# A change to a kernel

A Trainium2 kernel in raw Bass. Each change is traced through the code before it is run; then its result is given, and at the end why.

## The inputs

The reference program's inputs, by name, type and shape:

~~~text
L0_attn_a_x: float32 [8, 512, 128]
L0_attn_a_W_K: float32 [16, 64, 128]
L0_attn_a_W_Q: float32 [16, 64, 128]
L0_attn_a_W_V: float32 [16, 64, 128]
L0_attn_a_W_O: float32 [128, 1024]
L0_attn_b_attn_norm_w: float32 [128]
L0_attn_b_Wq: float32 [128, 1024]
L0_attn_b_Wk: float32 [128, 1024]
L0_attn_b_Wv: float32 [128, 1024]
L0_attn_b_Wo: float32 [1024, 128]
L0_attn_b_attn_out_norm_w: float32 [128]
L0_attn_b_mlp_norm_w: float32 [128]
L0_attn_b_Wgate: float32 [128, 512]
L0_attn_b_Wup: float32 [128, 512]
L0_attn_b_Wdown: float32 [512, 128]
L0_ffn_gamma: float32 [128]
L0_ffn_beta: float32 [128]
L0_ffn_Wr: float32 [128, 8]
L0_ffn_br: float32 [8]
L0_ffn_W1: float32 [8, 128, 512]
L0_ffn_b1: float32 [8, 512]
L0_ffn_W2: float32 [8, 512, 128]
L0_ffn_b2: float32 [8, 128]
~~~

## The kernel

This version passes the check below. Parts that the changes do not touch are left out, as marked.

~~~python
import concourse.bass as bass
from concourse import mybir
from contextlib import ExitStack, contextmanager
f32 = mybir.dt.float32
bf16 = mybir.dt.bfloat16
f32r = mybir.dt.float32r
u32 = mybir.dt.uint32
i32 = mybir.dt.int32
ALU = mybir.AluOpType
ACT = mybir.ActivationFunctionType
AX = mybir.AxisListType
P = 128
B, T, D = 8, 512, 128
NT = T // P
EPS = 1e-5
START = 8
# ... lines 17 to 20 left out
HB, DB = 8, 128
INTER = 512
E, F = 8, 512
FC = F // P
TOP = 2
BLK = 256
BT = BLK // P
MAX_BLOCKS = B * T // BLK
W = D + 2
REGION = B * T + BLK
def build_hybrid(nc, x, W_K, W_Q, W_V, W_O, attn_norm_w, Wq, Wk, Wv, Wo, out_norm_w, mlp_norm_w,
                 Wgate, Wup, Wdown, gamma, beta, Wr, br, W1, b1, W2, b2, out):
    root = ExitStack()
    with root:
        def sb(name, shape, dt=f32, at=root):
            return at.enter_context(nc.sbuf_tensor(name, shape, dt))
        def sem(name, at=root):
            if at is root:
                return at.enter_context(nc.semaphore(name))
            handle = nc.alloc_semaphore(name=name)
            at.semaphores.append(handle)
            return handle
# ... lines 43 to 52 left out
        bank = [root.enter_context(nc.psum_tensor(f"bank{k}", [P, 512], f32)) for k in range(8)]
# ... lines 54 to 56 left out
        WVO_hi, WVO_lo = sb("WVO_hi", [P, HB, DB + D], f32r), sb("WVO_lo", [P, HB, DB + D], f32r)
# ... lines 58 to 77 left out
        fill = sb("fill", [P, BT, W])
        blocks = sb("blocks", [P, E], i32)
        fill_at = sb("fill_at", [P, E], i32)
        region_at = sb("region_at", [P, E])
        full_blocks = sb("full_blocks", [P, MAX_BLOCKS])
        run_bf = sb("run_bf", [P, E], bf16)
        ones_bf = sb("ones_bf", [P, P], bf16)
# ... lines 85 to 93 left out
        ones = sb("ones", [E, P])
# ... lines 95 to 98 left out
        Wv_sb = z_sb[:, 3 * HB:4 * HB, :].rearrange("p h v -> p (h v)")
# ... lines 100 to 110 left out
        class Startup:
            CONSTS = 21
            BANKS = (4, 5, 6, 7, 2, 3, 2, 3)
# ... lines 114 to 384 left out
        def begin(eng, *semaphores):
            for s in semaphores:
                eng.sem_inc(s, START)
# ... lines 388 to 392 left out
        PRIMED = 16
        def prime(pool, *semaphores):
            for s in semaphores:
                col = primed[0]
                primed[0] += 1
                pool.dma_start(spare[:, col:col + 1], z_sb[0:1, B * NT, col:col + 1]).then_inc(s, PRIMED)
            for s in semaphores:
                pool.wait_ge(s, PRIMED)
# ... lines 401 to 565 left out
        class Folding:
# ... lines 567 to 576 left out
                self.c_done, self.c_ready, self.csum_done = sem("c_done", at), sem("c_ready", at), sem("csum_done", at)
                self.b2_c_ready, self.const_ready = sem("b2_c_ready", at), sem("const_ready", at)
# ... lines 579 to 583 left out
                self.Wv_hi_ready, self.low = sem("Wv_hi_ready", at), sem("fold_low", at)
                self.vo_product, self.vo_copied = sem("fold_vo_product", at), sem("fold_vo_copied", at)
                self.VO_hi_ready = sem("fold_VO_hi_ready", at)
            def pe_first(self, pe):
                pe.wait_ge(s_lin, 48)
                for job, src in enumerate((Wq_sb, Wq_sb, Wk_sb, Wk_sb)):
                    for m in range(4):
                        mm = nc.tensor.transpose(self.bankT[job][:, m * P:(m + 1) * P],
                                                 src[:, 4 * (job % 2) + m, :], ident[:, :])
                    mm.then_inc(self.product, 1)
            def pe_second(self, pe):
                pe.wait_ge(self.copied, 4)
                for k in range(2):
                    for m in range(4):
                        h = 4 * k + m
                        mm = nc.tensor.matmul(self.bankA[k][:, m * D:(m + 1) * D], self.WqT[:, h, :],
                                              self.WkT[:, h, :], start=True, stop=True)
                    mm.then_inc(self.product, 1)
                for k in range(2):
                    for m in range(4):
                        h = 4 * k + m
# ... lines 605 to 618 stand in the diff
                    for m in range(4):
                        h = 4 * k + m
# ... lines 621 to 635 stand in the diff
                    k = job % 2
                    act.wait_ge(self.product, job + 1)
# ... lines 638 to 640 left out
                nc.scalar.activation(WVO_hi[:, :, 0:DB], Wv_sb.rearrange("p (h v) -> p h v", v=DB),
                                     ACT.Copy).then_inc(self.Wv_hi_ready, 1)
            def act_second(self, act):
# ... lines 644 to 648 left out
                for k in range(2):
                    act.wait_ge(self.vo_product, k + 1)
# ... lines 651 to 656 stand in the diff
                        "p (h e) -> p h e", e=D), ACT.Copy, scale=DB ** 0.5).then_inc(self.VO_hi_ready, 1)
            def dve_early(self, dve):
                nc.vector.memset(self.rb1[:, :, :, :], 0.0).then_inc(self.rb1_clear, 1)
                dve.wait_ge(self.rb1_clear, 1)
                for e in range(E):
                    nc.vector.tensor_scalar(self.rb1[:, e, :, e], b1_col[:, e * FC:(e + 1) * FC], 0.0, None,
                                            ALU.max).then_inc(self.rb1_ready, 1)
            def dve_scale(self, dve):
# ... lines 665 to 670 stand in the diff
                                        ALU.add).then_inc(self.c_ready, 1)
# ... lines 672 to 691 stand in the diff
                                        ALU.add).then_inc(self.const_ready, 1)
                dve.wait_ge(self.const_ready, 1)
# ... lines 694 to 716 stand in the diff
                self.this_to = sb(name + "_x_this_to", [P, BT], at=at)
                self.to = sb(name + "_x_to", [P, BT], i32, at=at)
                self.xbT = sb(name + "_x_xbT", [P, BLK], at=at)
                self.hid = sb(name + "_x_hid", [P, FC, BLK], at=at) if hid is None else hid
                self.yb = sb(name + "_x_yb", [P, BT, D], at=at)
                self.bankX, self.bankH, self.bankY = bank[0], bank[1:1 + FC], bank[1 + FC:1 + FC + BT]
                self.loaded = sem(name + "_x_block_loaded", at)
                self.transposed = sem(name + "_x_block_transposed", at)
                self.xbT_ready = sem(name + "_x_xbT_ready", at)
                self.up_done = [sem(f"{name}_x_up_done{c}", at) for c in range(FC)]
                self.hid_ready = [sem(f"{name}_x_hid_ready{c}", at) for c in range(FC)]
                self.down_done = [sem(f"{name}_x_down_done{t}", at) for t in range(BT)]
                self.y_ready = [sem(f"{name}_x_y_ready{t}", at) for t in range(BT)]
                self.meta_ready = sem(name + "_x_meta_ready", at)
                self.this_to_ready = sem(name + "_x_this_to_ready", at)
                self.second_known = sem(name + "_x_second_known", at)
                self.to_ready = [sem(f"{name}_x_to_ready{t}", at) for t in range(BT)]
# ... lines 734 to 757 stand in the diff
                dve.wait_ge(self.counted, 1)
                nc.vector.tensor_copy(self.counts[:, :], route.bankR[:, 0:E]).then_inc(self.plan_step, 1)
                dve.wait_ge(self.plan_step, 1)
                nc.vector.tensor_tensor(self.fillf[:, :], self.counts[:, :], region_at[:, :],
                                        ALU.add).then_inc(self.plan_step, 1)
                nc.vector.tensor_tensor(self.over[:, :, :],
                                        self.counts[:, :].unsqueeze(2).to_broadcast([P, E, MAX_BLOCKS]),
                                        full_blocks[:, :].unsqueeze(1).to_broadcast([P, E, MAX_BLOCKS]),
                                        ALU.is_gt).then_inc(self.plan_step, 1)
                dve.wait_ge(self.plan_step, 3)
                nc.vector.tensor_copy(fill_at[:, :], self.fillf[:, :]).then_inc(self.plan_ready, 1)
                nc.vector.tensor_reduce(self.nblocks[:, :], self.over[:, :, :], AX.X,
                                        ALU.add).then_inc(self.plan_step, 1)
# ... lines 771 to 806 stand in the diff
                                         start=True, stop=True).then_inc(self.up_done[c], 1)
                    transpose(k + 1, k16 + 16)
                    for t in range(BT):
                        pe.wait_ge(self.y_ready[t], k)
                        for c in range(FC):
                            if t == 0 and c >= FC - 2:
                                pe.wait_ge(self.hid_ready[c], k + 1)
                            elif t == 0 and c == 0:
                                pe.wait_ge(self.hid_ready[1], k + 1)
# ... lines 816 to 837 stand in the diff
                    nc.vector.tensor_copy(self.meta[:, :, :], self.xb[:, :, D:D + 2]).then_inc(self.meta_ready, 1)
                    for c in range(FC):
                        dve.wait_ge(self.up_done[c], k)
# ... lines 841 to 847 stand in the diff
                    dve.wait_ge(self.second_known, k + 1)
                    for t in range(BT):
                        dve.wait_ge(self.to_ready[t], k)
                    nc.vector.tensor_tensor(self.this_to[:, :], self.second[:, :], self.meta[:, :, 0],
                                            ALU.add).then_inc(self.this_to_ready, 1)
                    prepare(k + 1, k16 + 16)
                    dve.wait_ge(self.this_to_ready, k + 1)
                    for t in range(BT):
                        dve.wait_ge(self.stored[t], k16 + (PRIMED - START))
                        nc.vector.tensor_copy(self.to[:, t:t + 1],
                                              self.this_to[:, t:t + 1]).then_inc(self.to_ready[t], 1)
# ... lines 859 to 876 stand in the diff
        with stage(clear=False) as st:
# ... lines 878 to 880 left out
            ahead = Ahead("a", st, LN, x_sb, 1.0, None, split=True, whole=False, bankT=bankQ)
# ... lines 882 to 894 left out
            folding = Folding(st, free, prob[:, 1, :, :].rearrange("p a s -> p (a s)")[:, 0:HB * D]
                              .rearrange("p (h e) -> p h e", e=D))
            experts = Experts("f1", st, hid=prob[:, 0, :, :].rearrange("p a s -> p (a s)")[:, 0:FC * BLK]
# ... lines 898 to 900 left out
            xnT_ready = sem("a_xnT_ready", st)
            q_done, k_done, v_done = sem("a_q_done", st), sem("a_k_done", st), sem("a_v_done", st)
            q_hi_ready, k_hi_ready = sem("a_q_hi_ready", st), sem("a_k_hi_ready", st)
            q_ready, k_ready, v_ready = sem("a_q_ready", st), sem("a_k_ready", st), sem("a_v_ready", st)
            scores_done = sem("a_scores_done", st)
            scores_seen = sem("a_scores_seen", st)
            masked = sem("a_masked", st)
            prob_ready = sem("a_prob_ready", st)
            rinv_ready = sem("a_rinv_ready", st)
            Vs_ready = sem("a_Vs_ready", st)
            z_done, zT_hi_ready, zT_ready = sem("a_z_done", st), sem("a_zT_hi_ready", st), sem("a_zT_ready", st)
            outT_done, outT_ready = sem("a_outT_done", st), sem("a_outT_ready", st)
            row_done = sem("a_row_done", st)
            x_done = sem("a_x_done", st)
# ... lines 915 to 925 left out
            def columns_of(n, which):
                wide = width[tiles_of(n)["big"]]
                return slice(0, wide) if which == "big" else slice(wide, 5 * P)
            ORDER = [("big", 0), ("big", 1), ("small", 0), ("small", 1)]
            AT = {"small": 0, "big": 1}
# ... lines 931 to 937 stand in the diff
                    def project_K(b, u, g):
                        pe.wait_ge(v_ready, START + b * PAIRS + g + 1)
                        matmul3(bankK[:, :], WKT_hi[:, g, :], WKT_lo[:, g, :], ahead.hi[:, u, :],
                                ahead.lo[:, u, :]).then_inc(k_done, 1)
                    def project_V(u, quarter, part):
                        pairs = slice(2 * quarter, 2 * quarter + 2)
                        for t in range(2):
                            tile = slice((2 * part + t) * P, (2 * part + t + 1) * P)
                            mm = matmul3(bankK[:, t * 256:(t + 1) * 256], ahead.hi[:, u, tile], ahead.lo[:, u, tile],
                                         WVT_hi[:, pairs, :], WVT_lo[:, pairs, :])
                        mm.then_inc(v_done, 1)
                    def scores(b, n):
                        g = n // 2
                        for which in ("big", "small"):
# ... lines 952 to 957 left out
                            for left, right in ((K_hi, Q_hi), (K_hi, Q_lo), (K_lo, Q_hi)):
                                for a in range(2):
                                    r = slice(DHA * a, DHA * a + DHA)
                                    mm = nc.tensor.matmul(bankS[which][a][:, 0:width[i]], left[r, g % 2, tile],
# ... lines 962 to 965 left out
                    def PV(b, m):
# ... lines 967 to 973 left out
                        for which in ("big", "small"):
                            for a in range(2):
                                heads = slice(DHA * a, DHA * a + DHA)
                                mm = nc.tensor.matmul(bankZ[heads, 0:width[tiles_of(m)[which]]],
# ... lines 978 to 983 left out
                    def out_of(b, g):
# ... lines 985 to 987 left out
                        for left, right in ((WOT_hi, zT_hi), (WOT_hi, zT_lo), (WOT_lo, zT_hi)):
                            mm = nc.tensor.matmul(bankO[:, :], left[:, g, :], right[:, g % 2, :],
# ... lines 990 to 1072 left out
                    each_row(pe, row)
# ... lines 1074 to 1077 left out
                    out_of(B - 1, PAIRS - 1)
                    turn_back(B - 1)
# ... lines 1080 to 1097 stand in the diff
                    for job in range(4):
                        startup.high(act, job)
                    ahead.act_evacuate(act, 0, 0, xnT_ready)
                    startup.high(act, 4)
                    startup.high(act, 5)
                    def evac_Q(b, g):
                        act.wait_ge(q_done, START + b * PAIRS + g + 1)
# ... lines 1105 to 1121 left out
                    def row(b, u):
# ... lines 1123 to 1161 left out
                    each_row(act, row)
                    evac_z(B - 1, PAIRS - 1)
                    evac_out(B - 1)
                    folding.act_first(act)
# ... lines 1166 to 1176 stand in the diff
                    startup.lower(dve, 0)
                    startup.lower(dve, 1)
# ... lines 1179 to 1181 left out
                    ahead.dve_low(dve, 0, 0, xnT_ready)
# ... lines 1183 to 1208 left out
                    def row(b, u):
# ... lines 1210 to 1261 left out
                    each_row(dve, row)
                    invert(B - 1, HALVES - 1)
                    low_z(B - 1, PAIRS - 2)
                    low_z(B - 1, PAIRS - 1)
                    x_add(B - 1)
# ... lines 1267 to 1286 stand in the diff
                        pool.wait_ge(v_ready, START + b * PAIRS + 2 * quarter + 2)
                        pool.wait_ge(rinv_ready, START + b * HALVES + m + 1)
                        nc.gpsimd.tensor_tensor(
                            Vs[:, m % 4, :, :].rearrange("p t (a d) -> p t a d", a=2),
                            V_sb[:, quarter % 2, small:big + 1:big - small, pair].rearrange("p t (a d) -> p t a d", a=2),
                            rinv[:, m % 4, :, :].unsqueeze(3).to_broadcast([P, 2, 2, DHA]),
                            ALU.mult).then_inc(Vs_ready, 1)
                    def row(b, u):
                        first, last = is_row(b, 0), is_row(b, B - 1)
                        scatter_too = not first and not is_row(b, 1)
                        for n in range(HALVES):
# ... lines 1298 to 1305 left out
                            if scatter_too and n in SCATTER_AT:
                                t, k = divmod(SCATTER_AT.index(n), TOP)
# ... lines 1308 to 1310 left out
                    each_row(pool, row)
                    scale_V(B - 1, HALVES - 1)
# ... lines 1313 to 1323 stand in the diff
            def __init__(self, name, at, ring):
                self.ring = ring
                self.rows = sb(name + "_crows", [P, ring, TOP, NT, D], at=at)
                self.loaded = [sem(f"{name}_rows_loaded{u}", at) for u in range(ring)]
                self.added = sem(name + "_experts_added", at)
                self.all_added = sem(name + "_row_added", at)
                self.of_sp = self.loaded
                self.of_dve = (self.added,)
            def load(self, sp, b, u, of=None):
                if not isinstance(b, int) or b >= self.ring:
                    sp.wait_ge(self.added, START + (b + 1 - self.ring) * TOP * NT)
                for k in range(TOP):
                    first = (b if of is None else of) * T + k * B * T
                    sp.dma_start(self.rows[:, u, k, :, :],
                                 yg[bass.ds(first, T), :].rearrange("(p t) d -> p t d", t=NT)
                                 ).then_inc(self.loaded[u], 16)
# ... lines 1340 to 1352 left out
        def combine_stage():
            with stage() as st:
                RING = 4
                combine = Combine("c", st, RING)
                with nc.Block() as block:
                    @block.sync
                    def _(sp):
# ... lines 1360 to 1366 left out
                    def _(dve):
# ... lines 1368 to 1373 left out
                    def _(act):
# ... lines 1375 to 1704 left out
        def mlp_stage():
            with stage(clear=False) as st:
# ... lines 1707 to 1716 left out
                experts = Experts("f2", st)
# ... lines 1718 to 1720 left out
                xn_ready, turned, xnT_ready = sem("m_xn_ready", st), sem("m_turned", st), sem("m_xnT_ready", st)
                gate_done, up_done = sem("m_gate_done", st), sem("m_up_done", st)
                silu_ready, act_ready = sem("m_silu_ready", st), sem("m_act_ready", st)
                row_done = sem("m_row_done", st)
                x_done = sem("m_x_done", st)
                x_complete = sem("m_x_complete", st)
                def slot_of(b):
                    return b % route.ring
# ... lines 1729 to 1735 stand in the diff
                            for t in range(NT):
                                mm = nc.tensor.transpose(bankT[:, t * P:(t + 1) * P], xn[:, b % 2, t, :], ident[:, :])
                            mm.then_inc(turned, 1)
                        def hidden(b, c):
                            n = b * C + c
                            pe.wait_ge(silu_ready, START + n - 1)
# ... lines 1742 to 1746 left out
                        def down(b):
                            pe.wait_ge(act_ready, START + (b + 1) * C)
                            pe.wait_ge(x_done, START + b - 1)
                            for t in range(NT):
                                for c in range(C):
                                    mm = nc.tensor.matmul(bankD[b % 2][:, t * D:(t + 1) * D],
# ... lines 1753 to 1773 left out
                        route.pe_logits(pe, LAST, slot_of(LAST))
# ... lines 1775 to 1784 stand in the diff
                                act.wait_ge(last_rstd, 1)
# ... lines 1786 to 1788 left out
                            ins.then_inc(xn_ready, 1)
                        def evacuate(b):
                            act.wait_ge(turned, START + b + 1)
# ... lines 1792 to 1815 left out
                                    nc.scalar.activation(warm[:, :], half[:, :], ACT.Silu)
# ... lines 1817 to 1827 stand in the diff
                            if b == LAST:
                                dve.wait_ge(last_sum, 1)
                            nc.vector.tensor_tensor(x_sb[:, b * NT:(b + 1) * NT, :], x_sb[:, b * NT:(b + 1) * NT, :],
                                                    bankD[b % 2][:, :].rearrange("p (t e) -> p t e", e=D),
                                                    ALU.add).then_inc(x_done, 1)
                        def route_stats(b):
                            dve.wait_ge(x_done, START + b + 1)
# ... lines 1835 to 1871 left out
                        route_normalise(LAST)
# ... lines 1873 to 1883 stand in the diff
                        for b in range(1, B):
                            route.norm.pool_power(pool, b - 1, slot_of(b - 1))
                            if b >= 2:
                                route.pool_scatter(pool, b - 2, slot_of(b - 2))
                        route.pool_scatter(pool, LAST - 1, slot_of(LAST - 1), 0, 2)
# ... lines 1889 to 1898 stand in the diff
        combine_stage()
# ... lines 1900 to 1919 left out
~~~

## The check

Each version is built for the chip and then run in the instruction-level simulator with its race detector on. The run must end, and the outputs must be finite and agree with the reference within bounds. A version can fail by a data race, a semaphore race, a deadlock, NaN or inf, wrong values, a read of memory that it has not written, or a refusal by the build. The simulator fills memory that was never written with NaN and refuses most reads of bytes that still belong to an earlier tile. The race detector takes semaphore waits and drains, with what follows from them, as order. Queue order serves between TensorE's matmuls and transposes, except in the row-tile case below; on another engine it does not order a compute instruction's write after an earlier compute instruction's read, whatever the distance. It also counts as data races, when nothing orders them, two engines on one PSUM bank and 32-partition quadrant, reads included; two matmuls from different row tiles of one tiling mode into one bank and quadrant; and two Pool instructions in which different Q7 cores both read or both write the same 16 partitions, the cores being counted from each operand's start partition. A wait on an engine's compute instruction covers its earlier compute instructions. Most reads of SBUF or PSUM bytes last written under another tensor's name are refused, padding included.

## Change 1, to the kernel above

~~~diff
--- before.py
+++ after.py
@@ -605,14 +605,20 @@
                         mm = nc.tensor.transpose(self.bankV[k][:, m * P:(m + 1) * P],
                                                  Wv_sb[:, h * DB:(h + 1) * DB], ident[:, :])
                     mm.then_inc(self.vo_product, 1)
-            def pe_third(self, pe):
+            def pe_c(self, pe, some):
                 pe.wait_ge(self.rb1_ready, E)
                 pe.wait_ge(s_big, 96)
-                for e in range(E):
+                for e in some:
                     for c in range(FC):
                         mm = nc.tensor.matmul(self.bankC[0:E, 0:D], self.rb1[:, e, c, :], W2_sb[:, e, c, :],
                                               start=(e == 0 and c == 0), stop=(e == E - 1 and c == FC - 1))
-                mm.then_inc(self.c_done, 1)
+                if E - 1 in some:
+                    mm.then_inc(self.c_done, 1)
+            def pe_third(self, pe):
+                pe.wait_ge(self.c_ready, 1)
+                pe.wait_ge(self.b2_c_ready, 1)
+                nc.tensor.matmul(self.bankC[0:E, 0:D], ones[:, 0:E], self.c[:, :], start=True,
+                                 stop=True).then_inc(self.csum_done, 1)
                 pe.wait_ge(self.scaled, 1)
                 for k in range(2):
                     pe.wait_ge(self.vo_copied, k + 1)
@@ -621,15 +627,12 @@
                         mm = nc.tensor.matmul(self.bankVO[k][:, m * D:(m + 1) * D], self.WvT[:, h, :], Wo_sb[:, h, :],
                                               start=True, stop=True)
                     mm.then_inc(self.vo_product, 1)
-                pe.wait_ge(self.c_ready, 1)
-                pe.wait_ge(self.b2_c_ready, 1)
-                nc.tensor.matmul(self.bankC[0:E, 0:D], ones[:, 0:E], self.c[:, :], start=True,
-                                 stop=True).then_inc(self.csum_done, 1)
+            def pe_last(self, pe):
                 pe.wait_ge(self.diag_ready, 1)
                 for g in range(2):
                     nc.tensor.matmul(self.bankM[g][:, :], ones[:, :], self.diag[:, 4 * g:4 * g + 4, :],
                                      start=True, stop=True).then_inc(self.moe_done, 1)
-                pe.wait_ge(self.low, 4)
+                pe.wait_ge(self.low, 5)
                 pe.wait_ge(self.moe_copied, 2)
             def act_first(self, act):
                 for job, dst in enumerate((self.WqT, self.WqT, self.WkT, self.WkT)):
@@ -651,6 +654,7 @@
                     nc.scalar.activation(self.WvT[:, 4 * k:4 * k + 4, :],
                                          self.bankV[k][:, :].rearrange("p (h e) -> p h e", e=D),
                                          ACT.Copy).then_inc(self.vo_copied, 1)
+            def act_third(self, act):
                 for k in range(2):
                     act.wait_ge(self.vo_product, k + 3)
                     nc.scalar.activation(WVO_hi[:, 4 * k:4 * k + 4, DB:], self.bankVO[k][:, :].rearrange(
@@ -665,6 +669,10 @@
                 dve.wait_ge(s_lin, 48)
                 nc.vector.tensor_scalar(Wo_sb[:, :, :], Wo_sb[:, :, :], out_norm_col, None,
                                         ALU.mult).then_inc(self.scaled, 1)
+            def dve_Wv(self, dve):
+                dve.wait_ge(self.Wv_hi_ready, 1)
+                nc.vector.tensor_tensor(WVO_lo[:, :, 0:DB], Wv_sb.rearrange("p (h v) -> p h v", v=DB),
+                                        WVO_hi[:, :, 0:DB], ALU.subtract).then_inc(self.low, 1)
             def dve_c(self, dve):
                 dve.wait_ge(self.c_done, 1)
                 nc.vector.tensor_tensor(self.c[:, :], self.bankC[0:E, 0:D], b2_sb[:, :],
@@ -672,20 +680,13 @@
                 dve.wait_ge(self.c_ready, 1)
                 nc.vector.tensor_tensor(self.b2_c[:, :], b2_sb[:, :], self.c[:, :],
                                         ALU.subtract).then_inc(self.b2_c_ready, 1)
-            def dve_last(self, dve):
+            def dve_const(self, dve):
                 for k in range(2):
                     four = slice(4 * k, 4 * k + 4)
                     dve.wait_ge(self.copied, 5 + k)
                     nc.vector.tensor_tensor(A_lo[:, four, :],
                                             self.bankA[k][:, :].rearrange("p (h e) -> p h e", e=D),
                                             A_hi[:, four, :], ALU.subtract).then_inc(self.low, 1)
-                for k in range(2):
-                    four = slice(4 * k, 4 * k + 4)
-                    dve.wait_ge(self.VO_hi_ready, k + 1)
-                    nc.vector.scalar_tensor_tensor(
-                        out=WVO_lo[:, four, DB:], in0=self.bankVO[k][:, :].rearrange("p (h e) -> p h e", e=D),
-                        scalar=DB ** 0.5, in1=WVO_hi[:, four, DB:], op0=ALU.mult,
-                        op1=ALU.subtract).then_inc(self.low, 1)
                 dve.wait_ge(self.csum_done, 1)
                 dve.wait_ge(self.b2_c_ready, 1)
                 nc.vector.tensor_tensor(self.const[:, :], self.bankC[0:E, 0:D], self.b2_c[:, :],
@@ -694,23 +695,31 @@
                 nc.vector.tensor_tensor(self.diag[:, :, :], self.const[:, :].unsqueeze(1).to_broadcast([E, E, D]),
                                         ident[0:E, 0:E].unsqueeze(2).to_broadcast([E, E, D]),
                                         ALU.mult).then_inc(self.diag_ready, 1)
+            def dve_last(self, dve):
+                for k in range(2):
+                    four = slice(4 * k, 4 * k + 4)
+                    dve.wait_ge(self.VO_hi_ready, k + 1)
+                    nc.vector.scalar_tensor_tensor(
+                        out=WVO_lo[:, four, DB:], in0=self.bankVO[k][:, :].rearrange("p (h e) -> p h e", e=D),
+                        scalar=DB ** 0.5, in1=WVO_hi[:, four, DB:], op0=ALU.mult,
+                        op1=ALU.subtract).then_inc(self.low, 1)
                 for g in range(2):
                     dve.wait_ge(self.moe_done, g + 1)
                     nc.vector.tensor_copy(moe_const[:, 4 * g:4 * g + 4, :],
                                           self.bankM[g][:, :].rearrange("p (e d) -> p e d", d=D)
                                           ).then_inc(self.moe_copied, 1)
-                dve.wait_ge(self.Wv_hi_ready, 1)
-                nc.vector.tensor_tensor(WVO_lo[:, :, 0:DB], Wv_sb.rearrange("p (h v) -> p h v", v=DB),
-                                        WVO_hi[:, :, 0:DB], ALU.subtract).then_inc(self.low, 1)
         class Experts:
             def __init__(self, name, at, hid=None):
                 self.counts = sb(name + "_x_counts", [P, E], at=at)
                 self.over = sb(name + "_x_over", [P, E, MAX_BLOCKS], at=at)
+                self.limit, self.early = sb(name + "_x_limit", [P, 2], at=at), sb(name + "_x_early", [P, 1], i32, at=at)
+                self.whole = sb(name + "_x_whole", [P, MAX_BLOCKS], at=at)
+                self.early_ready = sem(name + "_x_early_ready", at)
                 self.nblocks = sb(name + "_x_nblocks", [P, E], at=at)
                 self.fillf = sb(name + "_x_fillf", [P, E], at=at)
                 self.counted, self.plan_step = sem(name + "_x_counted", at), sem(name + "_x_plan_step", at)
                 self.plan_ready = sem(name + "_x_plan_ready", at)
-                self.filled = [sem(f"{name}_x_filled_{of}", at) for of in ("sp", "act")]
+                self.filled = [sem(f"{name}_x_filled_{of}", at) for of in ("even", "odd")]
                 self.xb = sb(name + "_x_xb", [P, BT, W], at=at)
                 self.second = sb(name + "_x_second", [P, BT], at=at)
                 self.meta = sb(name + "_x_meta", [P, BT, 2], at=at)
@@ -734,24 +743,40 @@
                 self.stored = [sem(f"{name}_x_tile_stored{t}", at) for t in range(BT)]
                 self.may_store = sem(name + "_x_may_store", at)
                 self.name = name
-            def each_block(self, eng, body, before=None):
+                self.of_pe = (self.transposed, *self.up_done, *self.down_done)
+                self.of_act = (*self.hid_ready,)
+                self.of_dve = (self.xbT_ready, self.meta_ready, self.this_to_ready, self.second_known,
+                               *self.to_ready, *self.y_ready)
+            def load_counts(self, eng):
+                eng.wait_ge(self.plan_ready, 2)
+                return [self.load_count(eng, e) for e in range(E)]
+            def load_count(self, eng, e):
+                return eng.value_load(blocks[0:1, e:e + 1], min_val=1, max_val=MAX_BLOCKS)
+            def each_block(self, eng, n, body, before=None, between=None):
                 count = eng.alloc_register(self.name + "_block")
                 dmas = eng.alloc_register(self.name + "_block_dmas")
                 eng.reg_mov(count, START)
                 eng.reg_mov(dmas, START)
-                n = [eng.value_load(blocks[0:1, e:e + 1], min_val=1, max_val=MAX_BLOCKS) for e in range(E)]
                 if before is not None:
                     before()
                 for e in range(E):
-                    with eng.Fori(0, n[e]) as i:
+                    if between is not None:
+                        between(e)
+                    with eng.Fori(0, self.load_count(eng, e) if n is None else n[e]) as i:
                         k, k16 = eng.snap(count), eng.snap(dmas)
-                        body(e, i * BLK + e * REGION, k, k16)
+                        if n is None:
+                            body(e, i, i * BLK + e * REGION, k)
+                        else:
+                            body(e, k, k16)
                         eng.reg_add(count, count, 1)
                         eng.reg_add(dmas, dmas, 16)
                 return eng.snap(count), eng.snap(dmas)
             def pe_count(self, pe, route):
                 pe.wait_ge(route.run_ready, START + 2 * B + 2)
                 pe.wait_ge(route.slot_ready, START + B)
+                for t in range(NT):
+                    nc.tensor.matmul(route.bankR[:, E:2 * E], ones_bf[:, :], route.sel[:, t, :],
+                                          start=(t == 0), stop=(t == NT - 1))
                 nc.tensor.matmul(route.bankR[:, 0:E], ones_bf[:, :], run_bf[:, :], start=True,
                                  stop=True).then_inc(self.counted, 1)
             def dve_plan(self, dve, route):
@@ -771,36 +796,62 @@
                 dve.wait_ge(self.plan_step, 4)
                 nc.vector.tensor_scalar(blocks[:, :], self.nblocks[:, :], 1.0, None,
                                         ALU.max).then_inc(self.plan_ready, 1)
-            BY_SP = 6
-            def fill(self, eng, some, filled):
+            def dve_early(self, dve, route):
+                dve.wait_ge(self.plan_step, 1)
+                nc.vector.tensor_tensor(self.limit[:, 0:1], self.counts[:, 0:1], route.bankR[:, E:E + 1],
+                                        ALU.subtract).then_inc(self.plan_step, 1)
+                dve.wait_ge(self.plan_step, 5)
+                nc.vector.tensor_scalar(self.limit[:, 1:2], self.limit[:, 0:1], 1.0 - BLK, None,
+                                        ALU.add).then_inc(self.plan_step, 1)
+                dve.wait_ge(self.plan_step, 6)
+                nc.vector.tensor_tensor(self.whole[:, :], self.limit[:, 1:2].to_broadcast([P, MAX_BLOCKS]),
+                                        full_blocks[:, :], ALU.is_gt).then_inc(self.plan_step, 1)
+                dve.wait_ge(self.plan_step, 7)
+                nc.vector.tensor_reduce(self.limit[:, 0:1], self.whole[:, :], AX.X, ALU.add).then_inc(self.plan_step, 1)
+                dve.wait_ge(self.plan_step, 8)
+                nc.vector.tensor_copy(self.early[:, :], self.limit[:, 0:1]).then_inc(self.early_ready, 1)
+            def fill(self, eng, some):
                 eng.wait_ge(self.plan_ready, 2)
                 for e in some:
                     first = eng.value_load(fill_at[0:1, e:e + 1], min_val=e * REGION, max_val=e * REGION + B * T)
                     eng.dma_start(xg[bass.ds(first, BLK), :].rearrange("(t p) d -> p t d", p=P),
-                                  fill[:, :, :]).then_inc(filled, 16)
+                                  fill[:, :, :]).then_inc(self.filled[e % 2], 16)
             def sp_work(self, sp, route):
-                begin(sp, self.loaded)
+                begin(sp, self.loaded, *self.filled)
+                sp.wait_ge(self.plan_ready, 2)
+                sp.wait_ge(self.early_ready, 1)
+                early = sp.value_load(self.early[0:1, 0:1], min_val=0, max_val=MAX_BLOCKS)
+                rows_of = [len(range(u, B, route.ring)) for u in range(route.ring)]
+                of_last = (B - 1) % route.ring
+                one_row = 16 * TOP * NT
                 def load(row, k):
                     sp.wait_ge(self.transposed, k)
                     sp.wait_ge(self.meta_ready, k)
                     sp.dma_start(self.xb[:, :, :], xg[bass.ds(row, BLK), :].rearrange("(t p) d -> p t d", p=P)
                                  ).then_inc(self.loaded, 16)
-                def rows_written():
-                    sp.wait_ge(self.filled[0], 16 * self.BY_SP)
-                    sp.wait_ge(self.filled[1], 16 * (E - self.BY_SP))
+                def first_rows_written():
                     for u in range(route.ring):
-                        sp.wait_ge(route.scattered[u], PRIMED + len(range(u, B, route.ring)) * 16 * TOP * NT)
-                end, _ = self.each_block(sp, lambda e, row, k, k16: load(row, k), rows_written)
+                        sp.wait_ge(route.scattered[u], PRIMED + (rows_of[u] - (u == of_last)) * one_row)
+                def all_rows_written(e):
+                    if e == 1:
+                        sp.wait_ge(route.scattered[of_last], PRIMED + rows_of[of_last] * one_row)
+                    if e >= 1:
+                        sp.wait_ge(self.filled[e % 2], START + 16 * (e // 2 + 1))
+                def block_load(e, i, row, k):
+                    if e == 0:
+                        late = i >= early
+                        sp.wait_ge(route.scattered[of_last], late * one_row + (PRIMED + (rows_of[of_last] - 1) * one_row))
+                        sp.wait_ge(self.filled[0], late * 16 + START)
+                    load(row, k)
+                end, _ = self.each_block(sp, None, block_load, first_rows_written, all_rows_written)
                 load(0, end)
-            def pe_work(self, pe):
-                begin(pe, self.transposed, *self.up_done, *self.down_done)
-                pe.wait_ge(self.plan_ready, 2)
+            def pe_work(self, pe, n):
                 def transpose(k, k16):
                     pe.wait_ge(self.loaded, k16 + 16)
                     for t in range(BT):
                         mm = nc.tensor.transpose(self.bankX[:, t * P:(t + 1) * P], self.xb[:, t, 0:D], ident[:, :])
                     mm.then_inc(self.transposed, 1)
-                def expert(e, row, k, k16):
+                def expert(e, k, k16):
                     pe.wait_ge(self.xbT_ready, k + 1)
                     for c in range(FC):
                         nc.tensor.matmul(self.bankH[c][:, 0:BLK], W1_sb[:, e, c * P:(c + 1) * P], self.xbT[:, :],
@@ -816,22 +867,20 @@
                             mm = nc.tensor.matmul(self.bankY[t][:, 0:D], self.hid[:, c, t * P:(t + 1) * P],
                                                   W2_sb[:, e, c, :], start=(c == 0), stop=(c == FC - 1))
                         mm.then_inc(self.down_done[t], 1)
-                self.each_block(pe, expert, lambda: transpose(START, START))
-            def act_work(self, act):
-                begin(act, *self.hid_ready)
-                act.wait_ge(self.plan_ready, 2)
-                def relu(e, row, k, k16):
+                self.each_block(pe, n, expert, lambda: transpose(START, START))
+            def act_work(self, act, n):
+                def relu(e, k, k16):
                     act.wait_ge(self.down_done[BT - 1], k)
                     for c in range(FC):
                         act.wait_ge(self.up_done[c], k + 1)
                         nc.scalar.activation(self.hid[:, c, :], self.bankH[c][:, 0:BLK], ACT.Relu,
                                              bias=b1_col[:, e * FC + c:e * FC + c + 1]
                                              ).then_inc(self.hid_ready[c], 1)
-                self.each_block(act, relu)
-            def dve_work(self, dve):
-                begin(dve, self.xbT_ready, self.meta_ready, self.this_to_ready, self.second_known, *self.to_ready,
-                      *self.y_ready)
-                dve.wait_ge(self.plan_ready, 2)
+                def fill_next(e):
+                    if 1 <= e < E - 1:
+                        self.fill(act, range(e + 1, e + 2))
+                self.each_block(act, n, relu, None, fill_next)
+            def dve_work(self, dve, n):
                 def prepare(k, k16):
                     dve.wait_ge(self.loaded, k16 + 16)
                     dve.wait_ge(self.this_to_ready, k)
@@ -841,7 +890,7 @@
                     dve.wait_ge(self.transposed, k + 1)
                     nc.vector.tensor_scalar(self.xbT[:, :], self.bankX[:, 0:BLK], gamma_col, beta_col, ALU.mult,
                                             ALU.add).then_inc(self.xbT_ready, 1)
-                def finish(e, row, k, k16):
+                def finish(e, k, k16):
                     dve.wait_ge(self.meta_ready, k + 1)
                     nc.vector.tensor_scalar(self.second[:, :], self.meta[:, :, 1], float(e), float(B * T),
                                             ALU.not_equal, ALU.mult).then_inc(self.second_known, 1)
@@ -859,18 +908,16 @@
                         dve.wait_ge(self.down_done[t], k + 1)
                         nc.vector.tensor_tensor(self.yb[:, t, :], self.bankY[t][:, 0:D],
                                                 moe_const[:, e, :], ALU.add).then_inc(self.y_ready[t], 1)
-                self.each_block(dve, finish, lambda: prepare(START, START))
-            def pool_work(self, pool):
-                prime(pool, *self.stored)
-                pool.wait_ge(self.plan_ready, 2)
-                def store(e, row, k, k16):
+                self.each_block(dve, n, finish, lambda: prepare(START, START))
+            def pool_work(self, pool, n):
+                def store(e, k, k16):
                     for t in range(BT):
                         pool.wait_ge(self.y_ready[t], k + 1)
                         pool.wait_ge(self.to_ready[t], k + 1)
                         pool.sem_inc(self.may_store, 1)
                         pool.indirect_dma_start(yg, bass.IndirectOffsetOnAxis(ap=self.to[:, t:t + 1], axis=0),
                                                 self.yb[:, t, :], None).then_inc(self.stored[t], 16)
-                _, end16 = self.each_block(pool, store)
+                _, end16 = self.each_block(pool, n, store)
                 for t in range(BT):
                     pool.wait_ge(self.stored[t], end16 + (PRIMED - START))
                     pool.sem_inc(self.may_store, 1)
@@ -931,7 +978,7 @@
             with nc.Block(no_gpsimd_drain=True) as block:
                 @block.tensor
                 def _(pe):
-                    begin(pe, q_done, k_done, v_done, scores_done, z_done, outT_done, row_done, ahead.tr, *route.of_pe)
+                    begin(pe, q_done, k_done, v_done, scores_done, z_done, outT_done, row_done, ahead.tr, *route.of_pe, *experts.of_pe)
                     def project_Q(b, u, g):
                         matmul3(bankQ[:, :], WQT_hi[:, g, :], WQT_lo[:, g, :], ahead.hi[:, u, :],
                                 ahead.lo[:, u, :]).then_inc(q_done, 1)
@@ -1080,18 +1127,22 @@
                     pe.wait_ge(x_done, START + B)
                     pe.wait_ge(v_ready, START + B * PAIRS)
                     folding.pe_first(pe)
+                    folding.pe_c(pe, range(0, E // 2))
                     route.norm.pe_transpose(pe, B - 1, 1)
                     route.pe_logits(pe, B - 1, 1)
                     folding.pe_second(pe)
                     route.pe_rank(pe, B - 1, 1)
                     pe.wait_ge(zT_ready, START + B * PAIRS)
                     pe.wait_ge(x_done, START + B)
+                    folding.pe_c(pe, range(E // 2, E))
                     experts.pe_count(pe, route)
                     folding.pe_third(pe)
-                    experts.pe_work(pe)
+                    counts = experts.load_counts(pe)
+                    folding.pe_last(pe)
+                    experts.pe_work(pe, counts)
                 @block.scalar
                 def _(act):
-                    begin(act, xnT_ready, q_hi_ready, k_hi_ready, v_ready, prob_ready, zT_hi_ready, outT_ready, *route.of_act)
+                    begin(act, xnT_ready, q_hi_ready, k_hi_ready, v_ready, prob_ready, zT_hi_ready, outT_ready, *route.of_act, *experts.of_act)
                     startup.act_small(act)
                     act.wait_ge(startup.const, startup.CONSTS)
                     nc.scalar.activation(warm[:, :], half[:, :], ACT.Exp)
@@ -1166,11 +1217,12 @@
                     route.norm.act_evacuate(act, B - 1, 1, route.xnT_ready)
                     route.act_exp(act, B - 1, 1)
                     folding.act_second(act)
-                    experts.fill(act, range(experts.BY_SP, E), experts.filled[1])
-                    experts.act_work(act)
+                    experts.fill(act, range(0, 2))
+                    folding.act_third(act)
+                    experts.act_work(act, experts.load_counts(act))
                 @block.vector
                 def _(dve):
-                    begin(dve, masked, q_ready, k_ready, rinv_ready, zT_ready, x_done, *ahead.of_dve, *route.of_dve)
+                    begin(dve, masked, q_ready, k_ready, rinv_ready, zT_ready, x_done, *ahead.of_dve, *route.of_dve, *experts.of_dve)
                     route.dve_begin(dve)
                     dve.wait_ge(s_x0, 16)
                     ahead.dve_stats(dve, 0, 0)
@@ -1267,20 +1319,24 @@
                     route_stats(B - 1, 1)
                     folding.dve_scale(dve)
                     route.dve_normalise(dve, B - 1, 1)
+                    folding.dve_Wv(dve)
                     for n in ROUTE_DVE:
                         for part in ROUTE_DVE[n]:
                             part(dve, B - 1, 1)
                     experts.dve_plan(dve, route)
+                    experts.dve_early(dve, route)
                     folding.dve_c(dve)
+                    folding.dve_const(dve)
+                    counts = experts.load_counts(dve)
                     folding.dve_last(dve)
                     dve.wait_ge(folding.moe_copied, 2)
-                    experts.dve_work(dve)
+                    experts.dve_work(dve, counts)
                 @block.gpsimd
                 def _(pool):
                     begin(pool, Vs_ready, *ahead.of_pool, *route.of_pool)
                     startup.pool(pool)
                     ahead.pool_rstd(pool, 0, 0)
-                    prime(pool, *route.scattered)
+                    prime(pool, *route.scattered, *experts.stored)
                     def scale_V(b, m):
                         quarter, small, big = m // 4, tiles_of(m)["small"], tiles_of(m)["big"]
                         pair = slice(2 * DHA * (m // 2 % 2), 2 * DHA * (m // 2 % 2) + 2 * DHA)
@@ -1313,11 +1369,10 @@
                     route.norm.pool_rstd(pool, B - 1, 1)
                     route.pool_scatter(pool, B - 2, 0)
                     route.pool_scatter(pool, B - 1, 1)
-                    experts.pool_work(pool)
+                    experts.pool_work(pool, experts.load_counts(pool))
                 @block.sync
                 def _(sp):
                     startup.sp(sp)
-                    experts.fill(sp, range(experts.BY_SP), experts.filled[0])
                     experts.sp_work(sp, route)
         head_weights.close()
         class Combine:
@@ -1729,7 +1784,7 @@
                 with nc.Block(no_gpsimd_drain=True) as block:
                     @block.tensor
                     def _(pe):
-                        begin(pe, turned, gate_done, up_done, row_done, *route.of_pe)
+                        begin(pe, turned, gate_done, up_done, row_done, *route.of_pe, *experts.of_pe)
                         def turn(b):
                             pe.wait_ge(xn_ready, START + b + 1)
                             pe.wait_ge(xnT_ready, START + b)
@@ -1775,10 +1830,10 @@
                         route.pe_rank(pe, LAST, slot_of(LAST))
                         experts.pe_count(pe, route)
                         pe.wait_ge(silu_ready, START + B * C)
-                        experts.pe_work(pe)
+                        experts.pe_work(pe, experts.load_counts(pe))
                     @block.scalar
                     def _(act):
-                        begin(act, xn_ready, xnT_ready, silu_ready, *route.of_act)
+                        begin(act, xn_ready, xnT_ready, silu_ready, *route.of_act, *experts.of_act)
                         def normalise(b):
                             act.wait_ge(turned, START + b - 1)
                             if b == LAST:
@@ -1817,11 +1872,11 @@
                         route.norm.act_evacuate(act, LAST, slot_of(LAST), route.xnT_ready)
                         route.act_exp(act, LAST, slot_of(LAST))
                         route.norm.act_update(act, LAST, slot_of(LAST))
-                        experts.fill(act, range(experts.BY_SP, E), experts.filled[1])
-                        experts.act_work(act)
+                        experts.fill(act, range(0, 2))
+                        experts.act_work(act, experts.load_counts(act))
                     @block.vector
                     def _(dve):
-                        begin(dve, act_ready, x_done, *route.of_dve)
+                        begin(dve, act_ready, x_done, *route.of_dve, *experts.of_dve)
                         route.dve_begin(dve)
                         def x_add(b):
                             dve.wait_ge(row_done, START + b + 1)
@@ -1873,11 +1928,12 @@
                         route_select(LAST)
                         route_place(LAST)
                         experts.dve_plan(dve, route)
-                        experts.dve_work(dve)
+                        experts.dve_early(dve, route)
+                        experts.dve_work(dve, experts.load_counts(dve))
                     @block.gpsimd
                     def _(pool):
                         begin(pool, *route.of_pool)
-                        prime(pool, *route.scattered)
+                        prime(pool, *route.scattered, *experts.stored)
                         pool_x_plus_z(LAST).then_inc(last_sum, 1)
                         pool.wait_ge(z_squares, 1)
                         pool_z_rstd(pool, LAST, z_mean, 1).then_inc(last_rstd, 1)
@@ -1889,10 +1945,9 @@
                         route.norm.pool_power(pool, LAST, slot_of(LAST))
                         route.pool_scatter(pool, LAST - 1, slot_of(LAST - 1), 2)
                         route.pool_scatter(pool, LAST, slot_of(LAST))
-                        experts.pool_work(pool)
+                        experts.pool_work(pool, experts.load_counts(pool))
                     @block.sync
                     def _(sp):
-                        experts.fill(sp, range(experts.BY_SP), experts.filled[0])
                         experts.sp_work(sp, route)
         linear_attention_stage()
         mlp_stage()
~~~

### Trace

1. Hunks in order.
- `pe_third` split: `pe_c(some)` accumulates `bankC[0:E, 0:D]`; csum now precedes the VO matmuls; `pe_last` holds the `bankM` matmuls and waits `low` 5.
- `act_third` takes the VO copies out of `act_second`.
- `dve_Wv`, `dve_const` and `dve_last` re-split the DVE folding (`low`, `const`, `diag`, `moe_copied`).
- `Experts.__init__`: new `limit`, `early`, `whole`, `early_ready`; `filled` keyed by parity; `of_pe/of_act/of_dve`.
- `each_block` takes counts `n` and a `between` hook; `load_counts` is new.
- `pe_count`: an extra matmul group in `bankR[:, E:2E]`. `dve_early` is new.
- `fill` runs on ACT only, experts 0 and 1 first, then one per expert. SP loads expert 0's early blocks before the last row is scattered.
- Both stages: `begin` and `prime` move to block start; call orders change.

2. Is `limit` right? `counts` minus `bankR[:, E:E+1]` subtracts the last row's selections for expert 0, provided `route.sel` still holds row B-1; it is read after `pe_rank` for B-1 and the `run_ready` wait. Then 255 is subtracted and the result compared with `full_blocks`, whose use in `over` implies 256j. With limit 511: 256 > 0 holds and 256 > 256 does not, giving 1 = floor(511/256). With 512: 257 > 256 holds, giving 2. With 0: none. So `early` lies in 0..16, inside the `value_load` bounds.

3. `plan_step` by hand: copy 1, fillf 2, over 3, reduce 4. `dve_early`: subtract 5, wait 5, add 6, wait 6, compare 7, wait 7, reduce 8, wait 8, copy. The reduce overwrites `limit[:, 0:1]`, which the add read; wait 7 covers the add. Every DVE read-after-write has its wait. Only one operand per instruction is in PSUM.

4. Does the second `start=True` in `bankR` spoil columns E:2E? The Trainium skill's PSUM page says such a start clears the bits of the whole bank, not the data. The first group is finished by then, so the 8 values stay. `counted` is on the later matmul and covers both groups. The later reader `dve_early` precedes `diag_ready` in DVE order, hence precedes `bankM`; `early_ready` precedes every expert load, hence `bankX`. The csum and VO writes go to banks that the old order already left unordered with the DVE copy of `bankR`, so they cannot share its bank.

5. Fill order and counts. ACT issues fills 0 and 1, then fill e+1 in `fill_next(e)` for e = 1..6, so all eight are issued. SP waits at e=1: `filled[1]` ≥ 24 (8 from `begin`, 16 from fill 1). At e=2: `filled[0]` ≥ 40 (fills 0, 2). At e=7: `filled[1]` ≥ 8+64 (fills 1, 3, 5, 7). Can a later fill meet an earlier wait? Fill 3 is issued at ACT's e=2, after relu of expert 1's last block, which needs loads that follow SP's e=1 wait. Fill 2 follows expert 0's last relu, so it follows every late wait of expert 0. With no late block, fills 0 and 2 may overlap, but 40 needs both in full. When `late` is 0 the threshold is 8, already met by SP's own `begin`.

6. Deadlock: PE's `transpose(k + 1, ...)` in the last block of expert e needs the first block of e+1, so fill e+1. ACT issues fill e+1 before expert e's relus, and reaches it after the relu of expert e-1's last block. That relu needs `up_done`, which PE increments before the next transpose. For e=0, fill 1 is already out. The chain moves.

7. DRAM: early blocks 0..early-1 lie below limit, rows from batches before B-1; `first_rows_written` waits for all of those. Row B-1 and fill 0 land at or above limit. Late blocks wait one more `one_row` and 16 on `filled[0]`. Expert 1 onward waits for the full scatter at e=1. Could `PRIMED + (rows-1) * one_row` be met by mixed scatters? Only if row B-1's scatter overlapped the preceding scatter of its ring slot; the slot-reuse wait is left out. Reuse of the slot's buffers calls for one, but it is not visible.

8. Attention cross-engine order. PE: `pe_c` second half, `pe_count`, csum (waits `c_ready`, `b2_c_ready`), VO, counts, `pe_last`. DVE: plan (needs `counted`), early, `dve_c` (needs `c_done`, already issued), `dve_const` (needs `csum_done`), then `dve_last` (needs `VO_hi_ready`). ACT: fills (need `plan_ready` 2), then `act_third` (needs `vo_product` 3, 4). No cycle. `dve_Wv` waits on `Wv_hi_ready` from `act_first`, which needs only `product` 4 from `pe_first`; `act_second` holds the later jobs. `low` totals 1+2+2 = 5, as awaited.

9. `bankC` now opens before `pe_transpose`, `pe_logits`, `pe_second` and `pe_rank`. Any of these in its bank would clear its bits, and one of `bankT`'s four banks would collide with ACT's copy. The old order shows that C is not in A, V or VO: V and VO ran unordered with its readers, and A was still to be read. Whether T, norm or rank shares it stands in lines left out. Earlier attention reads are covered by `x_done` ≥ START+B, since DVE issues `low_z` before `x_add`. `rb1_ready` and `s_big` are waited inside `pe_c`.

10. `bankM` formerly followed DVE's VO reads through `diag_ready`; now it follows the A reads and the const read, but not the VO reads. If M occupied VO's banks this would race with `act_third` and `dve_last`. If M occupies A's banks, `dve_const` keeps the A reads first. The assignment is left out.

11. Begins and primes: `of_pe`, `of_act` and `of_dve` list every semaphore that the removed begins raised; `loaded` and `filled` are begun by SP. `stored` is primed before any store, with as many spare columns in all. The removed per-engine `plan_ready` waits reappear in `load_counts`, and SP waits before its `value_load`. ACT's mid-loop `fill` rereads `fill_at`, unchanged within the stage. `late = i >= early` multiplied into a wait value rests on the builder's expressions, with no visible refusal.

12. Weighing: the printed waits close the scatter, fill, plan and folding chains. The remaining doubt is hidden bank sharing of `bankC` and `bankM`. The riskiest new access is SP's early load of expert 0 against row B-1's scatter, closed by `late * one_row + (PRIMED + (rows_of[of_last] - 1) * one_row)`. The forecast is a pass.

Verdict before the run: it passes the check (chance of passing: 70 in 100).

### Result

The version passed the check. It also gave the right result on a Trainium2 chip.

## Why change 1 passed

A near version failed with a data race:

~~~text
PsumBankConflict: PSUM bank conflict (core 0): DVE READ(bank0) and the earlier PE WRITE(bank0) both use PSUM bank 0, partitions 0-31, and nothing orders them: the earlier instruction is PE instruction #3278 and engine DVE is only synchronized with PE instructions through #3274.
Prior Instruction I-4355 :  PE Matmult out=[dt.float32@bank0_set+8:[[512, 128], [1, 8]]] in=[dt.bfloat16@f1_sel_set+24:[[32, 128], [1, 8]], dt.bfloat16@ones_bf_set:[[128, 128], [1, 128]]] start_tensor_calc=False stop_tensor_calc=True tile_size=(128, 128) tile_position=(0, 0)  update:S[f1_x_counted]++1
[cut]
~~~

From that version to this one:

~~~diff
--- before.py
+++ after.py
@@ -775,10 +775,9 @@
                 pe.wait_ge(route.run_ready, START + 2 * B + 2)
                 pe.wait_ge(route.slot_ready, START + B)
+                for t in range(NT):
+                    nc.tensor.matmul(route.bankR[:, E:2 * E], ones_bf[:, :], route.sel[:, t, :],
+                                          start=(t == 0), stop=(t == NT - 1))
                 nc.tensor.matmul(route.bankR[:, 0:E], ones_bf[:, :], run_bf[:, :], start=True,
                                  stop=True).then_inc(self.counted, 1)
-                for t in range(NT):
-                    mm = nc.tensor.matmul(route.bankR[:, E:2 * E], ones_bf[:, :], route.sel[:, t, :],
-                                          start=(t == 0), stop=(t == NT - 1))
-                mm.then_inc(self.counted, 1)
             def dve_plan(self, dve, route):
                 dve.wait_ge(self.counted, 1)
@@ -799,5 +798,4 @@
                                         ALU.max).then_inc(self.plan_ready, 1)
             def dve_early(self, dve, route):
-                dve.wait_ge(self.counted, 2)
                 dve.wait_ge(self.plan_step, 1)
                 nc.vector.tensor_tensor(self.limit[:, 0:1], self.counts[:, 0:1], route.bankR[:, E:E + 1],
~~~

The place most easily broken is the new group in `route.bankR[:, E:2 * E]`, beside the columns that `dve_plan` copies. Here the four `route.sel` matmuls come first, and the single `.then_inc(self.counted, 1)` sits on the `run_bf` matmul after them. `dve.wait_ge(self.counted, 1)` therefore covers all five PE writes. The check states that a wait on an engine's compute instruction covers its earlier compute instructions. The later `start=True` clears bits, not data (PSUM page), so the finished sums in E:2E stay for `dve_early`.

The near version put the increment on the `run_bf` matmul and issued the `route.sel` group after it. DVE, released at 1, could read bank0 while PE still wrote it. The message fits: the PE write is 8 columns at bank0+8, `stop_tensor_calc=True`, instruction #3278, with DVE synchronized only through #3274, four matmuls earlier. The DVE read is cut; likely it is the `tensor_copy` of `route.bankR[:, 0:E]`, because the near `dve_early` waited for `counted` 2 before its own read. Disjoint columns do not help. The deciding rule, from the check, the message and the PSUM page, is that two engines on one PSUM bank and quadrant need an order.

The passing version also ran right on a chip; whether the near one fails there is not run.

The trace in hindsight. The forecast was right. Step 4 decided it: "`counted` is on the later matmul and covers both groups", together with cleared bits leaving the data. The recounts agree: limits 511 and 512 give 1 and 2 blocks, `plan_step` runs to 8, the `filled` waits at e = 1, 2 and 7 are 24, 40 and 72, and `low` reaches 5.

Steps 7, 9 and 10 left slot reuse and the banks of `bankC` and `bankM` to left-out lines. The run reported no race over them, and the chip result was right. Step 12 ranked SP's early load as riskiest, while the near version broke at the bank of step 4, which step 12 did not name.

To carry over. When a matmul group is added to a PSUM bank that another engine reads after a semaphore, check that the group and the read are ordered, even if the columns are disjoint; here the increment sits on the last PE write before the read.
